# A change to a kernel

A Trainium2 kernel in raw Bass. Each change is traced through the code before it is run; then its result is given, and at the end why.

## The inputs

From the reference program:

~~~python
kernel_name = 'mk_hybrid_d1_jaxref_r8_b0eea7'
~~~

The reference program's inputs, by name, type and shape:

~~~text
L0_attn_a_x: float32 [4, 1024, 128]
L0_attn_a_Wv: float32 [128, 256]
L0_attn_a_bv: float32 [256]
L0_attn_a_Wg: float32 [128, 256]
L0_attn_a_bg: float32 [256]
L0_attn_a_Win: float32 [128, 128]
L0_attn_a_bin_: float32 [128]
L0_attn_a_Wout: float32 [256, 128]
L0_attn_a_bout: float32 [128]
L0_attn_a_g_qq: float32 [128]
L0_attn_a_b_qq: float32 [128]
L0_attn_a_g_qk: float32 [128]
L0_attn_a_b_qk: float32 [128]
L0_attn_a_g_lq: float32 [128]
L0_attn_a_b_lq: float32 [128]
L0_attn_a_g_lk: float32 [128]
L0_attn_a_b_lk: float32 [128]
L0_attn_b_q_w: float32 [16, 64, 128]
L0_attn_b_q_b: float32 [16, 1, 64]
L0_attn_b_k_w: float32 [16, 64, 128]
L0_attn_b_k_b: float32 [16, 1, 64]
L0_attn_b_v_w: float32 [16, 64, 128]
L0_attn_b_v_b: float32 [16, 1, 64]
L0_attn_b_l_w: float32 [128, 1024]
L0_attn_b_l_b: float32 [1, 128]
L0_ffn_Wr: float32 [128, 8]
L0_ffn_W1: float32 [8, 128, 512]
L0_ffn_b1: float32 [8, 512]
L0_ffn_W2: float32 [8, 512, 128]
L0_ffn_b2: float32 [8, 128]
~~~

## The kernel

This version passes the check below. Parts that the changes do not touch are left out, as marked.

~~~python
from contextlib import ExitStack
import concourse.bass as bass
from concourse import mybir
F32 = mybir.dt.float32
F32R = mybir.dt.float32r
BF16 = mybir.dt.bfloat16
U32 = mybir.dt.uint32
I32 = mybir.dt.int32
ALU = mybir.AluOpType
ACT = mybir.ActivationFunctionType
X_AXIS = mybir.AxisListType.X
P = 128
B = 4
S = 1024
T = S // P
HALF = 512
GROUP = 32
INNER = 256
EH = INNER // P
E = 8
CAP = int(S / E * 1.25)
HID = 512
HC = HID // P
SLOTS = E * CAP
ST = SLOTS // P
HEADS = 16
HD = 64
PAIRS = HEADS // 2
EPS = 1e-5
NEWTON = 3
SKIPPED = float(4 * B * SLOTS)
WQ, WQ2, WK, WV = 0, P, 2 * P, 3 * P
def bass_hybrid(nc, x, wv, bv, wg, win, wout, bout, cols_a, wr, w1, b1, w2, b2, wqkv, bqk, bvv, wl, bl, out):
    with ExitStack() as keep:
        def sb(name, shape, dt=F32, stack=keep):
            return stack.enter_context(nc.sbuf_tensor(name, shape, dt))
        def sem(name):
            return keep.enter_context(nc.semaphore(name))
        bank = keep.enter_context(nc.psum_tensor("bank", [P, 8, HALF], F32))
        xres = sb("xres", [P, B * T, P])
        xhat = sb("xhat", [P, T, P])
        xhat_r = sb("xhat_r", [P, T, P])
        xT = sb("xT", [P, S])
        xT_r = sb("xT_r", [P, S])
        ident = sb("ident", [P, P])
        stats = sb("stats", [P, B * T, 6])
        meanvar = sb("meanvar", [P, B * T, 2])
        rstd = sb("rstd", [P, B * T])
        half_var = sb("half_var", [P, B * T])
        varp = sb("varp", [P, B * T])
# ... lines 51 to 56 stand in the diff
        b2_sb = sb("b2_sb", [P, E])
        wr_sb = sb("wr_sb", [P, E])
        before = sb("before", [P, P], BF16)
        ones = sb("ones", [P, P], BF16)
        rev = sb("rev", [P, E])
        rowbase = sb("rowbase", [P, B, E])
        slot_no = sb("slot_no", [P, CAP])
        bl_sb = sb("bl_sb", [P, P])
        bout_sb = sb("bout_sb", [P, P])
        wl_sb = sb("wl_sb", [P, PAIRS, P])
        bqk_sb = sb("bqk_sb", [P, PAIRS, 3])
        bvv_sb = sb("bvv_sb", [P, PAIRS, P])
        wqkv_sb = sb("wqkv_sb", [P, PAIRS, 4 * P])
        xslots = nc.dram_tensor("xslots", [B * SLOTS, P], F32, kind="Internal").ap()
        owners = nc.dram_tensor("owners", [B * SLOTS, 2], F32, kind="Internal").ap()
        yslots = nc.dram_tensor("yslots", [B * SLOTS, P], F32, kind="Internal").ap()
# ... lines 73 to 78 stand in the diff
        a_split = sem("a_split")
        c_bias = sem("c_bias")
        consts = sem("consts")
        magic_set = sem("magic_set")
        pool_step = sem("pool_step")
        dve_step = sem("dve_step")
        zeroed = sem("zeroed")
        la_xhat, la_tr, la_xT, la_hi, la_lo = (sem(n) for n in ("la_xhat", "la_tr", "la_xT", "la_hi", "la_lo"))
        lf_xhat, lf_tr, lf_xT = (sem(n) for n in ("lf_xhat", "lf_tr", "lf_xT"))
        la_rstd, lf_rstd = sem("la_rstd"), sem("lf_rstd")
        a_bias, a_lq = sem("a_bias"), sem("a_lq")
        a_xproj, a_gproj, a_vproj, a_lktr = sem("a_xproj"), sem("a_gproj"), sem("a_vproj"), sem("a_lktr")
        a_sq, a_sl, a_kv, a_o, a_out = sem("a_sq"), sem("a_sl"), sem("a_kv"), sem("a_o"), sem("a_out")
        a_xs, a_gs, a_v, a_lkt, a_usq = sem("a_xs"), sem("a_gs"), sem("a_v"), sem("a_lkt"), sem("a_usq")
        a_feat, a_vbias, a_u, a_at = sem("a_feat"), sem("a_vbias"), sem("a_u"), sem("a_at")
        a_state, a_gated, a_res = sem("a_state"), sem("a_gated"), sem("a_res")
        f_lg, f_pos, f_str, f_h, f_y, f_ytr = (sem(n) for n in ("f_lg", "f_pos", "f_str", "f_h", "f_y", "f_ytr"))
        f_sub, f_exp, f_m, f_idx = sem("f_sub"), sem("f_exp"), sem("f_m"), sem("f_idx")
        f_kept = sem("f_kept")
        f_xs, f_ha, f_ya, f_ys = (sem(n) for n in ("f_xs", "f_ha", "f_ya", "f_ys"))
        f_sc, f_ld, f_st, f_comb = (sem(n) for n in ("f_sc", "f_ld", "f_st", "f_comb"))
        f_ga = [sem("f_ga0"), sem("f_ga1")]
        f_gb = [sem("f_gb0"), sem("f_gb1")]
        c_dup = [sem("c_dup0"), sem("c_dup1")]
        c_proj, c_hi, c_pev = (sem(n) for n in ("c_proj", "c_hi", "c_pev"))
        c_low, c_high, c_phalf, g_half = sem("c_low"), sem("c_high"), sem("c_phalf"), sem("g_half")
        c_qk, c_max, c_exp, c_vs, c_av = (sem(n) for n in ("c_qk", "c_max", "c_exp", "c_vs", "c_av"))
        c_ctx = [sem("c_ctx0"), sem("c_ctx1")]
        c_out, c_res = sem("c_out"), sem("c_res")
        m_xhat, m_tr, m_xT = (sem(n) for n in ("m_xhat", "m_tr", "m_xT"))
        g_full, g_free, g_xhat, g_exp, g_chosen, g_idx = (sem(n) for n in ("g_full", "g_free", "g_xhat", "g_exp", "g_chosen", "g_idx"))
        g_sc, g_ld, g_st, g_comb = (sem(n) for n in ("g_sc", "g_ld", "g_st", "g_comb"))
        g_ga = [sem("g_ga0"), sem("g_ga1")]
        t_hi, t_lo, t_oh = sem("t_hi"), sem("t_lo"), sem("t_oh")
        t_own, t_ld, t_w, t_sum, t_res = (sem(n) for n in ("t_own", "t_ld", "t_w", "t_sum", "t_res"))
        stored = sem("stored")
        waits = sem("waits")
        def hold(engine, s, value):
            engine.wait_ge(s, value)
            engine.sem_inc(waits, 1)
        class Steps:
            def __init__(self, engine, s):
                self.engine, self.sem, self.n = engine, s, 0
            def wait(self):
                self.engine.wait_ge(self.sem, self.n)
            def done(self, ins):
                self.n = self.n + 1
                ins.then_inc(self.sem, 1)
            def then(self, ins):
                self.done(ins)
                self.wait()
        per_row = {
            a_xproj: 2, a_gproj: 4, a_vproj: 4, a_lktr: 2, a_sq: 2, a_sl: 2, a_kv: 4, a_o: 4, a_out: 2,
            a_xs: 2, a_gs: 4, a_v: 4, a_lkt: 2, a_usq: 2, a_feat: 3, a_lq: 1, a_vbias: 4, a_u: 2, a_at: 2, a_state: T - 1,
            a_gated: 4, a_res: 2,
            f_lg: 1, f_pos: 1, f_str: 3, f_h: E, f_y: E, f_ytr: 3, f_sub: 1, f_exp: 1, f_m: 1, f_idx: 1,
            f_xs: 3, f_ha: E, f_ya: E, f_ys: 3, f_ld: 16, f_st: 16, f_comb: 2 * T,
        }
        LN_ROUTE, LN_MAIN, LN_NEXT, LN_BESIDE = 0, 5, 2, 4
        N_ROUTE, N_MAIN = T, [3 * T, 3 * T, 0, 2 * T]
        def shift_vector(v, step, c0, done, n=T):
            c = slice(c0, c0 + n)
            step.wait()
            nc.vector.scalar_tensor_tensor(out=shift[:, c], in0=meanvar[:, c, 0], scalar=-1.0, in1=rstd[:, c],
                                           op0=ALU.mult, op1=ALU.mult).then_inc(done, 1)
        def a_stats_vector(v, step, row):
            stats_vector(v, step, N_MAIN[row], row, range(T))
            aggr_vector(v, step, N_MAIN[row])
        def second_rstd_vector(v, step):
            newton_vector(v, step, N_MAIN[1], NEWTON, True)
            shift_vector(v, step, N_MAIN[1], la_rstd)
        def route_rstd_vector(v, step, k):
            c0, n = (min(N_ROUTE, N_MAIN[k + 2]), 2 * T) if k + 2 < B else (N_ROUTE, T)
            if k > 0:
                v.wait_ge(lf_xhat, 2 * k)
                v.wait_ge(la_xhat, 2 * (k + 2))
            newton_vector(v, step, c0, NEWTON, True, n)
            shift_vector(v, step, c0, lf_rstd, n)
        def xhat_scalar(c0, b, xh, half, done):
            for t in range(4 * half, 4 * half + 4):
# ... lines 159 to 161 left out
        def a_rows_scalar(a, row):
# ... lines 163 to 167 left out
            for half in range(2):
                xhat_scalar(N_MAIN[row], row, xhat, half, la_xhat)
# ... lines 170 to 177 left out
        def last_norm_vector(v, step):
            k = B - 1
            stats_vector(v, step, 0, k, range(T))
# ... lines 181 to 187 left out
        def bias_gpsimd(p, row):
            xb = xres[:, row * T:(row + 1) * T, :]
            p.wait_ge(la_xhat, 2 * (row + 1))
            nc.gpsimd.tensor_tensor(xb, xb, bout_sb[:].unsqueeze(1).to_broadcast([P, T, P]), ALU.add).then_inc(a_bias, 1)
        def xT_scalar(a, row, bk):
            for h in range(2):
                c = slice(h * HALF, (h + 1) * HALF)
                a.wait_ge(la_tr, 2 * row + h + 1)
                nc.scalar.activation(xT[:, c], bank[:, bk + h, :], ACT.Copy).then_inc(la_xT, 1)
                a.wait_ge(la_xT, 2 * row + h + 1)
                nc.scalar.activation(xT_hi[:, c], xT[:, c], ACT.Copy).then_inc(la_hi, 1)
        def xT_lo_vector(v, row):
            for h in range(2):
                c = slice(h * HALF, (h + 1) * HALF)
                v.wait_ge(la_hi, 2 * row + h + 1)
                nc.vector.tensor_tensor(xT_lo[:, c], xT[:, c], xT_hi[:, c].bitcast(F32), ALU.subtract).then_inc(la_lo, 1)
# ... lines 204 to 215 left out
        def route_turn_scalar(a, k, bk):
            for h in range(2):
                a.wait_ge(lf_tr, 2 * k + h + 1)
                nc.scalar.activation(xT_r[:, h * HALF:(h + 1) * HALF], bank[:, bk + h, :], ACT.Copy).then_inc(lf_xT, 1)
# ... lines 220 to 263 left out
        def slots_tensor(pe, m, src, places):
            pe.wait_ge(f_ld, 16 * (m + 1))
            for bk, lo, hi in places:
                for i in range(lo, hi):
                    ins = nc.tensor.transpose(bank[:, bk, cols(i - lo)], src[:, i, :], ident[:])
# ... lines 269 to 317 left out
        def first_norm_scalar(a):
            def beside(e):
                if e == E:
                    for h in range(2):
                        c = slice(h * HALF, (h + 1) * HALF)
                        a.wait_ge(m_tr, h + 1)
                        nc.scalar.activation(xT[:, c], bank[:, LN_MAIN + h, :], ACT.Copy).then_inc(m_xT, 1)
# ... lines 325 to 328 left out
        def slots_scalar(a, m, places):
            for i, (bk, lo, hi) in enumerate(places):
                a.wait_ge(f_str, 3 * m + i + 1)
                nc.scalar.activation(xsT[:, lo * P:hi * P], bank[:, bk, 0:(hi - lo) * P], ACT.Copy).then_inc(f_xs, 1)
        def experts_scalar(a, m, beside, kept_st=None):
# ... lines 334 to 354 left out
            for i, (bk, lo, hi) in enumerate(TR):
                a.wait_ge(f_ytr, 3 * m + i + 1)
                nc.scalar.activation(slots_sb[:, lo:hi, :], bank[:, bk, 0:(hi - lo) * P].rearrange("p (t c) -> p t c", c=P),
                                     ACT.Copy).then_inc(f_ys, 1)
        def logits_vector(v, step, m, bk):
# ... lines 360 to 362 left out
            nc.vector.tensor_tensor(lg[:], logits, over_e(nmax[:]), ALU.subtract).then_inc(f_sub, 1)
# ... lines 364 to 382 left out
        def over_experts_gpsimd(step, dst, src, n, op):
            a, b = halves_4[:, 0:n, :], halves_2[:, 0:n, :]
            step.then(nc.gpsimd.tensor_tensor(a, src[:, :, 0:4], src[:, :, 4:8], op))
            step.then(nc.gpsimd.tensor_tensor(b, a[:, :, 0:2], a[:, :, 2:4], op))
            step.then(nc.gpsimd.tensor_tensor(dst.unsqueeze(2), b[:, :, 0:1], b[:, :, 1:2], op))
# ... lines 388 to 414 left out
        def combine_tiles(v, step, m, b, k, tiles):
# ... lines 416 to 422 left out
            for t in tiles:
                xr = xres[:, bass.ds(b * T + t, 1), :].rearrange("p a c -> p (a c)")
# ... lines 425 to 490 left out
        wa_sb = sb("wa_sb", [P, P + 2 * INNER], stack=stage_a)
        wa_hi, wa_lo = (sb(n, [P, P + 2 * INNER], F32R, stack=stage_a) for n in ("wa_hi", "wa_lo"))
        WG, WVA = P, P + INNER
        wout_sb = sb("wout_sb", [P, EH, P], stack=stage_a)
        bv_sb = sb("bv_sb", [P, INNER], stack=stage_a)
        ca = sb("ca", [P, 11], stack=stage_a)
# ... lines 497 to 509 left out
        def a_tensor(pe, row, route=None, places=None, turn=False, slots=None):
            r = row + 1
            for h in range(2):
                pe.wait_ge(la_hi, 2 * row + h + 1)
                x_hi, x_lo, o = xT_hi[:, cols(h, HALF)], xT_lo[:, cols(h, HALF)], bank[:, 1 - h, :]
                nc.tensor.matmul(o, wa_hi[:, 0:P], x_hi, start=True, stop=False)
                nc.tensor.matmul(o, wa_lo[:, 0:P], x_hi, start=False, stop=False)
                pe.wait_ge(la_lo, 2 * row + h + 1)
                nc.tensor.matmul(o, wa_hi[:, 0:P], x_lo, start=False, stop=True).then_inc(a_xproj, 1)
# ... lines 519 to 521 left out
            for e in range(EH):
                c = slice(WG + e * P, WG + (e + 1) * P)
                for h in range(2):
                    x_hi, x_lo, o = xT_hi[:, cols(h, HALF)], xT_lo[:, cols(h, HALF)], bank[:, 4 - 2 * e + h, :]
                    nc.tensor.matmul(o, wa_hi[:, c], x_hi, start=True, stop=False)
                    nc.tensor.matmul(o, wa_lo[:, c], x_hi, start=False, stop=False)
                    nc.tensor.matmul(o, wa_hi[:, c], x_lo, start=False, stop=True).then_inc(a_gproj, 1)
            pe.wait_ge(a_res, 2 * r)
            for t in range(T):
# ... lines 531 to 533 left out
                nc.tensor.matmul(o, x_hi, wa_hi[:, WVA:], start=True, stop=False)
                nc.tensor.matmul(o, x_hi, wa_lo[:, WVA:], start=False, stop=False)
                ins = nc.tensor.matmul(o, x_lo, wa_hi[:, WVA:], start=False, stop=True)
# ... lines 537 to 595 left out
        def a_scalar(a, row, route=None, turn=False):
            r = row + 1
            for h in range(2):
                a.wait_ge(a_xproj, 2 * r + h + 1)
                nc.scalar.activation(base[:, cols(h, HALF)], bank[:, 1 - h, :], ACT.Silu, bias=ca[:, 2:3]).then_inc(a_xs, 1)
            for e in range(EH):
                for h in range(2):
                    a.wait_ge(a_gproj, 4 * r + 2 * e + h + 1)
                    nc.scalar.activation(gateT[:, e, cols(h, HALF)], bank[:, 4 - 2 * e + h, :], ACT.Silu,
                                         bias=ca[:, e:e + 1]).then_inc(a_gs, 1)
            a.wait_ge(a_xs, 2 * r + 2)
            nc.scalar.activation(lqT[:], base[:], ACT.Identity, bias=ca[:, 8:9], scale=ca[:, 7:8]).then_inc(a_lq, 1)
            for k in range(4):
                a.wait_ge(a_vbias, 4 * r + k + 1)
                nc.scalar.activation(vact[:, 2 * k:2 * k + 2, :], vact[:, 2 * k:2 * k + 2, :], ACT.Silu).then_inc(a_v, 1)
            for h in range(2):
                a.wait_ge(a_lktr, 2 * r + h + 1)
                nc.scalar.activation(lk[:, 4 * h:4 * h + 4, :], bank[:, 4 + h, :].rearrange("p (t c) -> p t c", c=P),
                                     ACT.Copy).then_inc(a_lkt, 1)
# ... lines 615 to 627 left out
        def a_residual_vector(v, row):
            r = row + 1
            v.wait_ge(a_bias, row + 1)
            for h in range(2):
                v.wait_ge(a_out, 2 * r + h + 1)
                xr = xres[:, row * T + 4 * h:row * T + 4 * h + 4, :]
                nc.vector.tensor_tensor(xr, bank[:, 6 + h, :].rearrange("p (t c) -> p t c", c=P), xr, ALU.add).then_inc(a_res, 1)
            hold(v, a_res, 2 * r + 2)
        def a_vector(v, step, row, route=None, places=None):
# ... lines 637 to 643 left out
            if route is not None:
                stats_vector(v, step, N_ROUTE, route, range(T))
                aggr_vector(v, step, N_ROUTE)
            v.wait_ge(a_xs, 2 * r + 2)
            for dst, c in ((lkT, 9), (qkT, 5), (qqT, 3)):
                nc.vector.tensor_scalar(dst[:], base[:], ca[:, c:c + 1], ca[:, c + 1:c + 2], ALU.mult, ALU.add).then_inc(a_feat, 1)
# ... lines 650 to 718 left out
        PJ = (6, 7)
# ... lines 720 to 806 left out
        def out_vector(v, pi, n, src):
# ... lines 808 to 811 left out
            xr = xres[:, b * T + 4 * n:b * T + 4 * n + 4, :]
            xr = xr.rearrange("p (b t) c -> p b t c", b=2)
            nc.vector.tensor_tensor(xr, src.rearrange("p b (t c) -> p b t c", c=P), xr, ALU.add).then_inc(c_res, 1)
        def qk_evac(a, pi, k, src):
# ... lines 816 to 819 left out
            dst = (kst if k < 2 else qst)[par][:, cols(k % 2, HALF)].rearrange("p (b c) -> p b c", c=HALF // 2)
            c, scale = ((2, 1.0), (2, 1.0), (0, HD ** -0.5), (1, HD ** -0.5))[k]
            nc.scalar.activation(dst, src, ACT.Identity, bias=bqk_sb[:, row, c:c + 1], scale=scale).then_inc(c_hi, 1)
        def v_evac(v, pi, k, src):
            v.wait_ge(c_proj, 6 * pi + k + 1)
            nc.vector.tensor_tensor(vst[pi % 2][:, 4 * (k - 4):4 * (k - 3), :].rearrange("p (b t) c -> p b t c", b=2),
                                    src.rearrange("p b (t c) -> p b t c", c=P),
# ... lines 827 to 892 left out
        def ctx_high_scalar(a, pi):
# ... lines 894 to 896 left out
            nc.scalar.activation(ctxT[pi % 2][:, cols(1, HALF)], bank[:, CX[1], :], ACT.Copy).then_inc(c_ctx[1], 1)
# ... lines 898 to 932 left out
        def turned(bk, lo, hi, src, r):
            for t in range(lo, hi):
                for c in range(2):
                    ins = nc.tensor.matmul(bank[rows(c), bk, cols(2 * t + r, HD)], src(t)[rows(r), rows(c)], ident[rows(r), rows(r)],
# ... lines 937 to 980 left out
        def chunk_scalar(a, g):
            b = g // STEPS
            n, kind, i = CHUNK[g]
            src = bank[:, PJ[1], :]
# ... lines 985 to 991 left out
            if kind == "xr":
                nc.scalar.activation(xT_r[:, cols(i, HALF)], src, ACT.Copy).then_inc(g_free, 1)
            elif kind == "ln":
                nc.scalar.activation(xTs[(b + 1) % 2][:, cols(i, HALF)], src, ACT.Copy).then_inc(g_free, 1)
            elif kind == "slots":
                lo, hi = TR[i][1:]
                nc.scalar.activation(xsT[:, lo * P:hi * P], src[:, 0:(hi - lo) * P], ACT.Copy).then_inc(g_free, 1)
            elif kind == "answers":
                lo, hi = TR[i][1:]
                nc.scalar.activation(slots_sb[:, lo:hi, :], src[:, 0:(hi - lo) * P].rearrange("p (t c) -> p t c", c=P),
                                     ACT.Copy).then_inc(g_free, 1)
            elif kind == "up":
                e = i // 2
                for c in range(2):
                    col = e * HC + 2 * (i % 2) + c
                    ins = nc.scalar.activation(hT[:, e % 2, 2 * (i % 2) + c, :], src[:, cols(c, CAP)], ACT.Relu, bias=b1_sb[:, col:col + 1])
                ins.then_inc(g_free, 1)
            else:
                nc.scalar.activation(yT[:, cols(i, CAP)], src[:, 0:CAP], ACT.Identity, bias=b2_sb[:, i:i + 1]).then_inc(g_free, 1)
        def row_of(b, t):
            return xres[:, b * T + t, :]
        def stats_vector(v, step, c0, b, tiles):
            for t in tiles:
                step.done(nc.vector.bn_stats(stats[:, c0 + t, :], row_of(b, t)))
# ... lines 1016 to 1020 left out
        def newton_vector(v, step, c0, rounds, first, n=T):
# ... lines 1022 to 1024 left out
            if first:
# ... lines 1026 to 1028 left out
                step.then(nc.vector.tensor_tensor(y.bitcast(I32), magic[:, c], z.bitcast(I32), ALU.subtract))
# ... lines 1030 to 1033 left out
        def xhat_vector(v, c0, b, xh, half, done):
            for t in range(4 * half, 4 * half + 4):
                c = c0 + t
                ins = nc.vector.tensor_scalar(xh[:, t, :], row_of(b, t), meanvar[:, c, 0:1], rstd[:, c:c + 1], ALU.subtract, ALU.mult)
            ins.then_inc(done, 1)
        def c_norm_vector(v, step, b, piece):
            c0 = T
            if piece < 2:
                stats_vector(v, step, c0, b, range(4 * piece, 4 * piece + 4))
# ... lines 1043 to 1054 left out
            else:
                xb = xres[:, b * T:(b + 1) * T, :]
                v.wait_ge(m_xhat, 2 * (b + 1))
                step.done(nc.vector.tensor_tensor(xb, xb, bl_sb[:].unsqueeze(1).to_broadcast([P, T, P]), ALU.add))
        def f_norm_vector(v, step, b, piece):
            fb, c0 = (b - 1) % B, 0
            if piece < 2:
                if b > 0:
                    v.wait_ge(c_res, 2 * (PAIRS * b - 1) + 1 + piece)
                stats_vector(v, step, c0, fb, range(4 * piece, 4 * piece + 4))
# ... lines 1065 to 1076 left out
        def f_route_vector(v, step, b, piece):
# ... lines 1078 to 1086 left out
            if piece == 0:
                v.wait_ge(g_full, n_lg + 1)
                step.then(nc.vector.tensor_reduce(nmax[:], logits, X_AXIS, ALU.max))
                nc.vector.tensor_tensor(lg[:], logits, over_e(nmax[:]), ALU.subtract).then_inc(g_free, 1)
# ... lines 1091 to 1128 left out
        def first_combine_vector(v, step, fb, k, tiles):
# ... lines 1130 to 1134 left out
            src = yg if fb == 1 else yg2
            for t in tiles:
                c = k * T + t
                nc.vector.scalar_tensor_tensor(out=row_of(fb, t), in0=src[:, k, t, :], scalar=wtok_ring[:, fb, c:c + 1], in1=row_of(fb, t),
# ... lines 1139 to 1313 left out
        def store_out(sp, b):
            sp.dma_start(out[b * S:(b + 1) * S, :].rearrange("(t p) c -> p t c", p=P),
                         xres[:, b * T:(b + 1) * T, :]).then_inc(stored, 16)
# ... lines 1317 to 1339 left out
        def first_gathers(p):
            for fb, dst, done, g0 in ((1, yg, f_ga, 1), (2, yg2, f_gb, 9)):
                hold(p, f_comb, 2 * T * 2)
                hold(p, f_st, 16 * (fb + 2))
                for k in range(2):
                    for t in range(T):
# ... lines 1346 to 1348 left out
                        nc.gpsimd.indirect_dma_start(out=dst[:, k, t, :], out_offset=None, in_=yslots[:, :],
# ... lines 1350 to 1395 left out
        def split_last(p, step):
            hold(p, lf_xhat, 2 * B)
            for h in range(2):
# ... lines 1399 to 1401 left out
                nc.gpsimd.tensor_tensor(xh_lo[:, t, :], xhat_r[:, t, :], xh_hi[:, t, :].bitcast(F32), ALU.subtract).then_inc(t_lo, 1)
# ... lines 1403 to 1415 left out
            step.done(nc.gpsimd.tensor_scalar(skip[:], kept[:], -SKIPPED, SKIPPED, ALU.mult, ALU.add))
            step.then(nc.gpsimd.tensor_tensor(owner[:, :, :, 1], ptop[:], kept[:], ALU.mult))
            step.then(nc.gpsimd.tensor_tensor(skip[:], rowf[:], skip[:], ALU.add))
            p.wait_ge(g_sc, 256 * B)
            nc.gpsimd.tensor_copy(row_s[:], skip[:]).then_inc(f_idx, 1)
            hold(p, f_idx, B + 1)
            for k in range(2):
                for t in range(T):
                    nc.gpsimd.indirect_dma_start(out=owners[:, :], out_offset=bass.IndirectOffsetOnAxis(ap=row_s[:, k, t:t + 1], axis=0),
                                                 in_=owner[:, k, t, :], in_offset=None,
                                                 bounds_check=B * SLOTS - 1, oob_is_err=False).then_inc(t_own, 16)
        def spread_vector(v, step, m, b):
            v.wait_ge(f_pos, m + 1)
            pos = bank[:, 1, 0:T * E].rearrange("p (t e) -> p t e", e=E)
            step.done(nc.vector.tensor_scalar(keepmat[:], pos, float(CAP), None, ALU.is_lt))
            nc.vector.tensor_scalar(tmp[:], pos, float(CAP - 1), None, ALU.min).then_inc(f_kept, 1)
            step.then(nc.vector.tensor_tensor(key[:], oh[:, 0], oh[:, 1], ALU.add))
            step.then(nc.vector.tensor_tensor(kept_e[:], keepmat[:], key[:], ALU.mult))
            v.wait_ge(f_kept, B)
            step.then(nc.vector.scalar_tensor_tensor(out=place[:], in0=tmp[:], scalar=1.0, in1=kept_e[:], op0=ALU.add, op1=ALU.mult))
            for t in range(T):
                nc.vector.tensor_tensor(oh_t[t].rearrange("p (e c) -> p e c", c=CAP), slot_no[:].unsqueeze(1).to_broadcast([P, E, CAP]),
                                        place[:, t, :].unsqueeze(2).to_broadcast([P, E, CAP]), ALU.is_equal).then_inc(t_oh, 1)
        def weights_vector(v, m):
            v.wait_ge(f_str, 3 * (m + 1))
            v.wait_ge(t_hi, 3)
            v.wait_ge(t_ld, 16)
            for i in range(ST):
                nc.vector.tensor_scalar(answer_w[:, i, :], token_no[:], slot_owner[:, i, 0:1], slot_owner[:, i, 1:2],
                                        ALU.is_equal, ALU.mult).then_inc(t_w, 1)
        def answers_tensor(pe, m):
            def product(i, t):
                return nc.tensor.matmul(bank[:, t // 4, cols(t % 4)], answer_w[:, i, cols(t)], slots_sb[:, i, :],
                                        start=(i == 0 and t % 4 == 0), stop=(i == ST - 1 and t % 4 == 3))
            for n, (bk, lo, hi) in enumerate(TR[:2]):
                pe.wait_ge(f_ys, 3 * m + n + 1)
                for i in range(lo, hi):
                    pe.wait_ge(t_w, i + 1)
                    for t in range(T):
                        product(i, t)
            pe.wait_ge(f_ys, 3 * (m + 1))
            pe.wait_ge(t_w, ST)
            for t in range(T):
                for i in range(TR[2][1], ST):
                    ins = product(i, t)
                if t % 4 == 3:
                    ins.then_inc(t_sum, 1)
        def answers_vector(v):
            for h in range(2):
                v.wait_ge(t_sum, h + 1)
                xr = xres[:, (B - 1) * T + 4 * h:(B - 1) * T + 4 * h + 4, :]
                nc.vector.tensor_tensor(xr, bank[:, h, :].rearrange("p (t c) -> p t c", c=P), xr, ALU.add).then_inc(t_res, 1)
        def spread_tensor(pe, m):
            pe.wait_ge(t_lo, 2)
            for t in range(T):
                pe.wait_ge(t_oh, t + 1)
                for bk, lo, hi in SPREAD:
                    for part in (xh_hi, xh_lo):
                        ins = nc.tensor.matmul(bank[:, bk, 0:(hi - lo) * P], part[:, t, :],
                                               oh_t[t][:, lo * P:hi * P],
                                               start=(t == 0 and part is xh_hi), stop=(t == T - 1 and part is xh_lo))
                    if t == T - 1:
                        ins.then_inc(f_str, 1)
        def last_norm_tensor(pe):
            def beside(e):
                if e == 2:
                    route_turn_tensor(pe, B - 1, LN_ROUTE)
                    logits_tensor(pe, B - 1, LN_ROUTE)
                if e == 5:
                    positions(pe, B, POS_F)
            return beside
        def last_norm_scalar(a):
            def beside(e):
                if e == 2:
                    route_turn_scalar(a, B - 1, LN_ROUTE)
                if e == 3:
                    probs_scalar(a, B)
            return beside
        stage_t.close()
        block = keep.enter_context(nc.Block())
# ... lines 1496 to 1504 stand in the diff
            sp.dma_start(xres[:, T:, :], xv[:, T:, :]).then_inc(load_x, 16)
            sp.dma_start(wr_sb[:], wr).then_inc(load_r, 16)
            sp.dma_start(bl_sb[:], bl.partition_broadcast(P)).then_inc(load_f, 16)
            sp.dma_start(b1_sb[:], b1).then_inc(load_f, 16)
            sp.dma_start(b2_sb[:], b2).then_inc(load_f, 16)
            sp.dma_start(wl_sb[:], wl).then_inc(load_f, 16)
            sp.wait_ge(zeroed, ZEROED)
            sp.dma_start(w1_sb[:], w1.rearrange("e p h -> p e h")).then_inc(load_f, 16)
            sp.dma_start(w2_sb[:], w2.rearrange("e (c p) n -> p e c n", p=P)).then_inc(load_f, 16)
            sp.dma_start(wqkv_sb[:], wqkv).then_inc(load_c, 16)
            sp.dma_start(bqk_sb[:], bqk).then_inc(load_c, 16)
            sp.dma_start(bvv_sb[:], bvv.partition_broadcast(P)).then_inc(load_c, 16)
            load_slots(sp, 1, 0)
            hold(sp, a_res, 2 * (B + 1))
            for m, dst in ((2, slots2), (3, slots3)):
                if m == 3:
                    store_slots(sp, 1, 0)
                hold(sp, f_sc, 256 * m)
                hold(sp, f_ld, 16 * m)
                sp.dma_start(dst, xslots[(m - 1) * SLOTS:m * SLOTS, :].rearrange("(i p) c -> p i c", p=P)).then_inc(f_ld, 16)
            store_slots(sp, 2, 1)
            store_slots(sp, 3, 2)
            c_sync(sp)
            store_slots(sp, B, B - 2)
            hold(sp, t_own, 256)
            sp.dma_start(slot_owner[:], owners[(B - 1) * SLOTS:B * SLOTS, :].rearrange("(i p) c -> p i c", p=P)).then_inc(t_ld, 16)
            for h in range(2):
                hold(sp, t_res, h + 1)
                r = slice((B - 1) * S + h * HALF, (B - 1) * S + (h + 1) * HALF)
                sp.dma_start(out[r, :].rearrange("(t p) c -> p t c", p=P),
                             xres[:, (B - 1) * T + 4 * h:(B - 1) * T + 4 * h + 4, :]).then_inc(stored, 16)
            hold(sp, g_comb, 2 * T * B)
            store_out(sp, B - 2)
            sp.wait_ge(stored, 16 * (B + 1))
        @block.gpsimd
# ... lines 1540 to 1545 stand in the diff
            step.done(nc.gpsimd.memset(ones[:], 1.0))
            step.done(nc.gpsimd.memset(m_quad[:], 0.0))
            step.done(nc.gpsimd.memset(m_lin[:], 0.0))
            step.done(nc.gpsimd.iota(rev[:], [[-1, E]], base=E, channel_multiplier=0, allow_small_or_imprecise_dtypes=True))
            step.done(nc.gpsimd.iota(slot_no[:], [[1, CAP]], base=1, channel_multiplier=0, allow_small_or_imprecise_dtypes=True))
            step.done(nc.gpsimd.iota(rowbase[:], [[SLOTS, B], [CAP, E]], base=0, channel_multiplier=0,
                                     allow_small_or_imprecise_dtypes=True))
            step.wait()
            step.then(nc.gpsimd.affine_select(out=ident[:], in_=ident[:], compare_op=ALU.is_equal, fill=0.0, base=0,
                                              pattern=[[-1, P]], channel_multiplier=1))
            step.then(nc.gpsimd.affine_select(out=before[:], in_=before[:], compare_op=ALU.is_gt, fill=0.0, base=0,
                                              pattern=[[1, P]], channel_multiplier=-1))
            for g in range(P // GROUP):
                r = slice(g * GROUP, (g + 1) * GROUP)
                step.then(nc.gpsimd.memset(m_quad[r, r], float(INNER) ** -0.5))
                if g < P // GROUP - 1:
                    step.then(nc.gpsimd.memset(m_lin[r, (g + 1) * GROUP:P], 1.0))
                step.then(nc.gpsimd.affine_select(out=m_quad[r, r], in_=m_quad[r, r], compare_op=ALU.is_ge, fill=0.0, base=0,
                                                  pattern=[[1, GROUP]], channel_multiplier=-1))
# ... lines 1565 to 1571 stand in the diff
            nc.gpsimd.dma_start(owners.rearrange("(p i) c -> p (i c)", p=P), xhat_r[:, 0, 0:B * SLOTS * 2 // P]).then_inc(zeroed, 16)
            p.wait_ge(zeroed, ZEROED)
            for row in range(1, 3):
                bias_gpsimd(p, row)
            place_gpsimd(p, step, 1)
            scatter_in_attention(p, 1, 3)
            scatter_in_next(p, 1)
            place_gpsimd(p, step, 2)
            scatter_in_attention(p, 2)
            for i in range(3):
                beside_expert(p, i)
                scatter(p, 2, [13 + i])
            place_gpsimd(p, step, 3)
            hold(p, f_idx, 4)
            for i in range(8):
                beside_expert(p, 3 + i)
                scatter(p, 3, [2 * i, 2 * i + 1])
            gather(p, step, 1, 0)
            c_gpsimd(p)
            split_last(p, step)
            owners_gpsimd(p, step)
# ... lines 1593 to 1601 stand in the diff
            a_scalar(a, 3, 2)
            a.wait_ge(load_f, 96)
            slots_scalar(a, 1, TR)
            experts_scalar(a, 1, lambda e: None)
            slots_scalar(a, 2, SPREAD)
            experts_scalar(a, 2, lambda e: None, 16 * 2)
            slots_scalar(a, 3, SPREAD)
            experts_scalar(a, 3, first_norm_scalar(a), 16 * 3)
            c_scalar(a)
            slots_scalar(a, B, TR[:2] + [(0, *TR[2][1:])])
            experts_scalar(a, B, last_norm_scalar(a))
            slots_scalar(a, B + 1, SPREAD)
            experts_scalar(a, B + 1, lambda e: None, 16 * (B + 1))
# ... lines 1615 to 1631 stand in the diff
            a_vector(v, step, 3, 2, 1)
            kept_vector(v, step, 3, POS_F)
            combine_vector(v, step, 1, 0)
            v.wait_ge(la_tr, 2 * B)
            for piece in range(7):
                c_norm_vector(v, step, 0, piece)
            c_vector(v, step)
            last_norm_vector(v, step)
            logits_vector(v, step, B, LN_ROUTE)
            choose_vector(v, step, B)
            spread_vector(v, step, B, B - 1)
            weights_vector(v, B + 1)
            f_combine_vector(v, step, B, 0, range(T))
            answers_vector(v)
            f_combine_vector(v, step, B, 1, range(T))
        @block.tensor
# ... lines 1648 to 1654 stand in the diff
            a_tensor(pe, 3, 2, 1, slots=1)
            pe.wait_ge(load_f, 96)
            pe.wait_ge(f_sub, 4)
            experts_tensor(pe, 1, third_places_tensor(pe), (a_res, 10))
            pe.wait_ge(f_kept, 3)
            slots_tensor(pe, 2, slots2, SPREAD)
            experts_tensor(pe, 2, lambda e: None)
            slots_tensor(pe, 3, slots3, SPREAD)
            experts_tensor(pe, 3, first_norm_tensor(pe))
            c_tensor(pe)
            experts_tensor(pe, B, last_norm_tensor(pe), (c_res, 2 * NPAIRS))
            spread_tensor(pe, B)
            experts_tensor(pe, B + 1, lambda e: None)
            answers_tensor(pe, B + 1)
ZEROED = 16 * (2 * (B * ST // T) + 1)
def kernel(**inputs):
    import numpy as np
    import concourse.bacc as bacc
    from concourse.bass_utils import run_bass_kernel_spmd
    def get(name):
        return np.asarray(inputs["L0_" + name])
    def attn(name):
        return get("attn_a_" + name)
    cols_a = np.stack([*attn("bg").reshape(EH, P), attn("bin_")] +
                      [attn(n) for n in ("g_qq", "b_qq", "g_qk", "b_qk", "g_lq", "b_lq", "g_lk", "b_lk")], axis=1)
    def pairs(c, swap):
        w, b = get(f"attn_b_{c}_w").reshape(PAIRS, 2, HD, P), get(f"attn_b_{c}_b").reshape(PAIRS, 2, HD)
        w, b = (w[:, ::-1], b[:, ::-1]) if swap else (w, b)
        return w.reshape(PAIRS, P, P).transpose(2, 0, 1), b.reshape(PAIRS, P).T
    parts = [pairs(c, swap) for c, swap in (("q", False), ("q", True), ("k", False), ("v", False))]
    wqkv = np.stack([w for w, b in parts], axis=2).reshape(P, PAIRS, 4 * P)
    bqk = np.stack([b for w, b in parts[:3]], axis=2)
    arrays = {
        "x": attn("x").reshape(B * S, P), "wv": attn("Wv"), "bv": attn("bv"), "wg": attn("Wg"), "win": attn("Win"),
        "wout": attn("Wout"), "bout": attn("bout"), "cols_a": cols_a, "wr": get("ffn_Wr"), "w1": get("ffn_W1"),
        "b1": get("ffn_b1").reshape(E * HC, P).T, "w2": get("ffn_W2"), "b2": get("ffn_b2").T,
        "wqkv": wqkv, "bqk": bqk, "bvv": get("attn_b_v_b").reshape(PAIRS, P),
        "wl": get("attn_b_l_w").T.reshape(PAIRS, P, P).transpose(1, 0, 2), "bl": get("attn_b_l_b").reshape(P),
    }
    arrays = {n: np.ascontiguousarray(a) for n, a in arrays.items()}
    nc = bacc.Bacc("TRN2", target_bir_lowering=False, num_devices=1)
    args = {n: nc.dram_tensor("in_" + n, a.shape, mybir.dt.from_np(a.dtype), kind="ExternalInput").ap() for n, a in arrays.items()}
    result = nc.dram_tensor("out_x", (B * S, P), F32, kind="ExternalOutput").ap()
    bass_hybrid(nc, **args, out=result)
    r = run_bass_kernel_spmd(nc, [{"in_" + n: a for n, a in arrays.items()}], core_ids=[0])
    return r.results[0]["out_x"].reshape(B, S, P)
~~~

## The check

Each version is built for the chip and then run in the instruction-level simulator with its race detector on. The run must end, and the outputs must be finite and agree with the reference within bounds. A version can fail by a data race, a semaphore race, a deadlock, NaN or inf, wrong values, a read of memory that it has not written, or a refusal by the build. The simulator fills memory that was never written with NaN and refuses most reads of bytes that still belong to an earlier tile.

## Change 1, to the kernel above

~~~diff
--- before.py
+++ after.py
@@ -51,6 +51,8 @@
         newton = sb("newton", [P, B * T])
         shift = sb("shift", [P, B * T])
         magic = sb("magic", [P, B * T], I32)
+        warm = sb("warm", [P, 1])
+        warmed = sem("warmed")
         w1_sb = sb("w1_sb", [P, E, HID])
         w2_sb = sb("w2_sb", [P, E, HC, P])
         b1_sb = sb("b1_sb", [P, E * HC])
@@ -73,6 +75,7 @@
         load_x0 = sem("load_x0")
         load_x = sem("load_x")
         load_a = sem("load_a")
+        load_w = sem("load_w")
         load_f = sem("load_f")
         load_r = sem("load_r")
         load_c = sem("load_c")
@@ -1496,9 +1499,11 @@
         @block.sync
         def _(sp):
             xv = x.rearrange("(t p) c -> p t c", p=P)
-            sp.dma_start(xres[:, 0:T, :], xv[:, 0:T, :]).then_inc(load_x0, 16)
-            for dst, src in ((wa_sb[:, 0:P], win), (wa_sb[:, WG:WVA], wg), (wa_sb[:, WVA:], wv), (ca[:], cols_a)):
-                sp.dma_start(dst, src).then_inc(load_a, 16)
+            for h in range(2):
+                sp.dma_start(xres[:, 4 * h:4 * h + 4, :], xv[:, 4 * h:4 * h + 4, :]).then_inc(load_x0, 16)
+            for dst, src in ((wa_sb[:, 0:P], win), (wa_sb[:, WG:WVA], wg), (wa_sb[:, WVA:], wv)):
+                sp.dma_start(dst, src).then_inc(load_w, 16)
+            sp.dma_start(ca[:], cols_a).then_inc(load_a, 16)
             sp.dma_start(bout_sb[:], bout.partition_broadcast(P)).then_inc(load_a, 16)
             sp.dma_start(bv_sb[:], bv.partition_broadcast(P)).then_inc(load_a, 16)
             sp.dma_start(wout_sb[:], wout.rearrange("(e p) c -> p e c", p=P)).then_inc(load_a, 16)
@@ -1540,6 +1545,7 @@
         def _(p):
             step = Steps(p, pool_step)
             nc.gpsimd.memset(magic[:], 0x5f3759df).then_inc(magic_set, 1)
+            nc.gpsimd.memset(warm[:], 0.0).then_inc(magic_set, 1)
             step.done(nc.gpsimd.memset(xhat_r[:], 0.0))
             step.done(nc.gpsimd.memset(ident[:], 1.0))
             step.done(nc.gpsimd.memset(before[:], 1.0))
@@ -1565,7 +1571,11 @@
             for s, count in per_row.items():
                 p.sem_inc(s, count)
             p.sem_inc(consts, 1)
-            p.wait_ge(load_a, 112)
+            p.wait_ge(load_w, 48)
+            p.wait_ge(a_split, 1)
+            nc.gpsimd.tensor_tensor(wa_lo[:], wa_sb[:], wa_hi[:].bitcast(F32), ALU.subtract).then_inc(a_split, 1)
+            p.wait_ge(load_a, 64)
+            p.wait_ge(la_lo, 2)
             bias_gpsimd(p, 0)
             for slots, i in [(d, i) for d in (xslots, yslots) for i in range(B * ST // T)]:
                 nc.gpsimd.dma_start(slots[i * S:(i + 1) * S, :].rearrange("(t p) c -> p t c", p=P), xhat_r[:]).then_inc(zeroed, 16)
@@ -1593,9 +1603,13 @@
             c_gather(p, B, range(2))
         @block.scalar
         def _(a):
+            a.wait_ge(magic_set, 2)
+            nc.scalar.activation(warm[:], warm[:], ACT.Silu).then_inc(warmed, 1)
+            a.wait_ge(load_w, 48)
+            nc.scalar.activation(wa_hi[:], wa_sb[:], ACT.Copy).then_inc(a_split, 1)
             a.wait_ge(consts, 1)
             xT_scalar(a, 0, LN_MAIN)
-            a.wait_ge(load_a, 112)
+            a.wait_ge(load_a, 64)
             a_scalar(a, 0, None, True)
             a_scalar(a, 1, 0, True)
             a_scalar(a, 2, 1, True)
@@ -1615,17 +1629,16 @@
         @block.vector
         def _(v):
             v.wait_ge(magic_set, 1)
-            v.wait_ge(load_x0, 16)
             step = Steps(v, dve_step)
-            stats_vector(v, step, N_MAIN[0], 0, range(T))
+            for h in range(2):
+                v.wait_ge(load_x0, 16 * (h + 1))
+                stats_vector(v, step, N_MAIN[0], 0, range(4 * h, 4 * h + 4))
             aggr_vector(v, step, N_MAIN[0])
             newton_vector(v, step, N_MAIN[0], NEWTON, True)
             for half in range(2):
                 xhat_vector(v, N_MAIN[0], 0, xhat, half, la_xhat)
             v.wait_ge(consts, 1)
-            v.wait_ge(load_a, 112)
-            step.then(nc.vector.tensor_copy(wa_hi[:], wa_sb[:]))
-            nc.vector.tensor_tensor(wa_lo[:], wa_sb[:], wa_hi[:].bitcast(F32), ALU.subtract).then_inc(a_split, 1)
+            v.wait_ge(load_a, 64)
             a_vector(v, step, 0)
             a_vector(v, step, 1, 0)
             a_vector(v, step, 2, 1, 0)
@@ -1648,7 +1661,7 @@
         def _(pe):
             pe.wait_ge(consts, 1)
             a_turn_tensor(pe, 0, LN_MAIN)
-            pe.wait_ge(a_split, 1)
+            pe.wait_ge(a_split, 2)
             a_tensor(pe, 0, turn=True)
             a_tensor(pe, 1, 0, turn=True)
             a_tensor(pe, 2, 1, 0, turn=True)
~~~

### Trace

1. Hunks in order.
- New `warm` [P,1] F32 in SBUF and semaphore `warmed`.
- New semaphore `load_w`.
- Sync queue: the row-0 load into `xres[:, 0:8, :]` becomes two DMAs of four tiles, each adding 16 to `load_x0`. The three weight loads move to `load_w`. `cols_a`, `bout`, `bv` and `wout` stay on `load_a`.
- Pool: second memset (`warm`), also on `magic_set`.
- Pool: waits `load_w` 48 and `a_split` 1, computes `wa_lo` (+1 on `a_split`), waits `load_a` 64 and `la_lo` 2, then `bias_gpsimd(p, 0)`.
- Scalar: waits `magic_set` 2, Silu on `warm`, waits `load_w` 48, copies `wa_sb` to `wa_hi` (+1 on `a_split`), later waits `load_a` 64.
- Vector: stats per half behind `load_x0` 16 and 32; the split of the weights is gone; `load_a` 64.
- PE: `a_split` 2.

2. Counts. `load_w` receives 3 DMAs, 48 in total, and both readers wait for 48. `load_a` receives ca, bout, bv and wout, 64 in total, and all three readers wait for 64. The old total was 7 × 16 = 112 = 48 + 64. Each of these waits asks for its semaphore's whole total, so no subset of increments can meet it.

3. `load_x0`. The writer is
`for h in range(2): sp.dma_start(xres[:, 4 * h:4 * h + 4, :], ...).then_inc(load_x0, 16)`.
No wait stands between the trips. After both are issued the queue goes on to the weights. The total is 32.
The reader is `v.wait_ge(load_x0, 16 * (h + 1))` followed by `stats_vector(..., range(4 * h, 4 * h + 4))`.
Trip h=0: wait 16, then `bn_stats` reads `xres` tiles 0 to 3. Trip h=1: wait 32, then tiles 4 to 7.
Question: does the value 16 mean that the first DMA has landed? Each half has 128 partitions outermost, so each DMA spreads over 16 engines, and each engine posts +1 when its share lands. With both in flight, 15 engines may have finished DMA 0 and one of those may also have finished its share of DMA 1. The semaphore reads 16 while one share of DMA 0, eight partitions, is missing. The Trainium skill's DMA page describes exactly this: two DMAs in flight on one semaphore let the earlier wait pass through the later one's engine completions, and completion is not FIFO per issuing engine. Nothing else orders the first half before `bn_stats`, because the only other wait before it is `magic_set` 1, which comes from Pool. The wait for 16 can therefore be met by different increments. The wait for 32 is sound.

4. Other printed DMA waits, for contrast. `load_x0` was one DMA with one wait for 16. `load_f` is waited at 96, its total for six DMAs. `f_ld` is waited at 16 * (m+1), but the sync queue does `hold(sp, f_ld, 16 * m)` before issuing the next load of slots 2 and 3. `stored` is waited at its full 16 * (B + 1). None of these is a partial wait over two unordered printed DMAs. The body of `scatter` is left out, so its protection cannot be stated.

5. `magic_set`. Pool increments to 1 after `magic` and to 2 after `warm`. Vector waits 1 for `magic`, scalar waits 2. Could the `warm` memset finish first and satisfy vector's 1? Each core takes the instructions in order, and an instruction completes only when all eight cores have done their share; the second's completion thus follows the first's. The value 1 means `magic` is written.

6. `warm`. It is written by memset before scalar reads it through `magic_set` 2. The Silu is in place on one column per partition. No other printed line reads `warm`, and no one waits for `warmed`. The Silu function is already used by `a_scalar`. Legal and ordered.

7. `a_split`. Scalar adds the first 1 after `wa_hi`. Pool adds its 1 only after `p.wait_ge(a_split, 1)`, so that wait can be met by scalar alone. PE's 2 needs both. Operands: scalar writes F32R as it does for `xT_hi`; Pool subtracts an F32R bitcast as `split_last` does for `xh_lo`. Both are in SBUF, so Pool's ban from PSUM is not touched. The widths all are P + 2*INNER = 640 columns.

8. Waits that went with the removed vector block. Formerly `a_split` also implied all seven loads for PE. Does PE now read `wout_sb` too early? The output product needs gated values (`a_gated`), which vector makes after `v.wait_ge(load_a, 64)`. The lines of that product are left out, but the data it needs passes through vector and scalar, both of which wait 64. `ca` is read by `a_scalar` after scalar's own 64. The weights are covered by `a_split` 2.

9. Deadlock through `la_lo` 2 on Pool. Pool raises `consts` before this wait. PE then turns row 0, scalar fills `xT` and `xT_hi` (`la_hi` 1, 2), and `xT_lo_vector` raises `la_lo` to 2. Scalar's split of the weights comes ahead of this and needs only `load_w` and `magic_set`. Vector's call of `xT_lo_vector` stands in left-out lines; only `a_residual_vector` waits `a_bias`, and it needs `a_out`, which lies behind PE's `la_lo` waits. No cycle shows. `zeroed` comes later on Pool, and the sync queue's wait for it follows every load that these chains need.

10. PE's earlier start. Projection banks are 1 and 0, gate banks 4, 5, 2, 3, and the turn of row 0 used banks 5 and 6. The gate product into bank 5 follows PE's `la_hi` 2, which scalar raises after it has read both turn banks. No bank conflict arises in row 0.

11. Weighing. The split of the weights, the table warm-up and the moved bias close on their semaphores. The fault is the first vector wait, `load_x0` at 16 with two unordered DMAs behind it. It is met at the very start of the kernel, before any other changed wait depends on it. Its consequence would be a read of `xres` racing with DMA 0, but the ambiguous wait itself is the nearer description. The remaining doubt is whether the checker treats two DMAs of one queue as ordered. The forecast is a semaphore race on `load_x0`.

Verdict before the run: it fails with a semaphore race (chance of passing: 15 in 100).

### Result

The version failed with a semaphore race.

~~~text
SemaphoreRace: DVE (I-4051) waits for semaphore $101 load_x0 >= 16, which can be met by SP (I-52) (incremented it to 16) and also by SP (I-53) (incremented it to 32): on hardware the wait may pass after either.
~~~

## Trying a fix

Step 3 found this fault: the DVE wait I-4051 for `load_x0` >= 16 counts either I-52 or I-53, the two SP loads of `xres` halves. Each half needs its own semaphore, which keeps both loads in flight; no other printed wait shows the slip.

~~~diff
--- before.py
+++ after.py
@@ -74,4 +74,5 @@
         yslots = nc.dram_tensor("yslots", [B * SLOTS, P], F32, kind="Internal").ap()
         load_x0 = sem("load_x0")
+        load_x1 = sem("load_x1")
         load_x = sem("load_x")
         load_a = sem("load_a")
@@ -1501,5 +1502,5 @@
             xv = x.rearrange("(t p) c -> p t c", p=P)
             for h in range(2):
-                sp.dma_start(xres[:, 4 * h:4 * h + 4, :], xv[:, 4 * h:4 * h + 4, :]).then_inc(load_x0, 16)
+                sp.dma_start(xres[:, 4 * h:4 * h + 4, :], xv[:, 4 * h:4 * h + 4, :]).then_inc((load_x0, load_x1)[h], 16)
             for dst, src in ((wa_sb[:, 0:P], win), (wa_sb[:, WG:WVA], wg), (wa_sb[:, WVA:], wv)):
                 sp.dma_start(dst, src).then_inc(load_w, 16)
@@ -1632,5 +1633,5 @@
             step = Steps(v, dve_step)
             for h in range(2):
-                v.wait_ge(load_x0, 16 * (h + 1))
+                v.wait_ge((load_x0, load_x1)[h], 16)
                 stats_vector(v, step, N_MAIN[0], 0, range(4 * h, 4 * h + 4))
             aggr_vector(v, step, N_MAIN[0])
~~~

Each wait now asks for the whole total of a semaphore that one DMA alone raises, so 16 means that its half of `xres` has landed. Vector waits for both before `xhat_vector`. One more semaphore is taken, and its cost against the limit is small. The remaining risk is a second fault in the moved split of the weights or in left-out lines that the first message hid. Chance of passing: 85 in 100.

The patched version passed the check.

The run confirms that a semaphore for each half settles the wait for the first load, and that the program then ends with values within bounds; it was not run on a chip. The patch cures the fault without added order: both loads still go out together. It takes one more semaphore and gives up no part of the change. No other printed place needs mending. The moved weight split and the warm-up passed only together with the rest.

## Why change 1 failed

The rule comes from the message and from the Trainium skill's DMA page: each SDMA engine posts its own +1, so with two DMAs in flight on one semaphore only the full total proves that the first has landed. Before the change one load raised `load_x0` and one wait asked for its whole 16.

A chip would be exposed too: the page reports stale partitions on trn2 in this pattern. For this kernel that is not run.

The trace in hindsight. The forecast was right, and by the right cause. Step 3 decided it.

The doubt in step 11, whether the checker orders two DMAs of one queue, is settled: it does not order them here. The patched version keeps the weight split, `warm` and the moved bias, so the conclusions of steps 5 to 10 are borne out in the simulator only.

Step 4's "its full 16 * (B + 1)" rests partly on left-out lines: 80 needs five stores and three are printed. Steps 8 to 10 lean on left-out lines too (the banks of the value product are not printed), and in step 7 the declaration of `xT_hi` is not printed.

To carry over. When several DMAs share a semaphore, as after a split, check every wait below the full total: unless each DMA that the wait does not count is ordered after the wait, or after the completion of those that it counts, a part that is waited for alone needs its own semaphore.
